# A change to a kernel

A Trainium2 kernel in raw Bass. Each change is traced through the code before it is run; then its result is given, and at the end why.

## The inputs

The reference program's inputs, by name, type and shape:

~~~text
L0_attn_x: float32 [16, 256, 128]
L0_attn_gamma_in: float32 [128]
L0_attn_Wq: float32 [128, 1024]
L0_attn_Wk: float32 [128, 1024]
L0_attn_Wv: float32 [128, 1024]
L0_attn_gnn_w: float32 [2, 64, 64]
L0_attn_gnn_b: float32 [2, 64]
L0_attn_lin_w: float32 [64, 64]
L0_attn_lin_b: float32 [64]
L0_attn_Wo: float32 [1024, 128]
L0_attn_gamma_out: float32 [128]
L0_ffn_norm_weight: float32 [128]
L0_ffn_router_weight: float32 [8, 128]
L0_ffn_gate_up_weight: float32 [8, 704, 128]
L0_ffn_down_weight: float32 [8, 128, 352]
L0_ffn_residual_alpha: float32 []
~~~

## The kernel

This version passes the check below. Parts that the changes do not touch are left out, as marked.

~~~python
from contextlib import ExitStack
import concourse.bass as bass
from concourse import mybir
P = 128
BATCHES, TOKENS, DIM = 16, 256, 128
HEADS, DHEAD = 16, 64
PAIRS = HEADS // 2
TILES = TOKENS // P
HD = HEADS * DHEAD
ALL = BATCHES * TOKENS
EXPERTS, HID = 8, 352
SORTED = BATCHES - 2
KEPT = BATCHES - SORTED
BT = KEPT * TILES
BLOCK = BT * P
CHOICES = 2
SIDE = TILES * CHOICES
ROOM = SORTED * TILES
STEPS = SORTED * SIDE + EXPERTS
UNROLL = 4
GROUPS = STEPS // UNROLL
SLOT_ROWS = (EXPERTS * ROOM + EXPERTS) * P
CLEAR = 8
CHUNKS = [(c, min(P, HID - c)) for c in range(0, HID, P)]
NC = len(CHUNKS)
EPS_LN, EPS_RMS = 1e-5, 1e-6
MASKED = -3.0e38
SCALE = DHEAD ** -0.5
f32, f32r, bf16, u32 = mybir.dt.float32, mybir.dt.float32r, mybir.dt.bfloat16, mybir.dt.uint32
ALU = mybir.AluOpType
ACT = mybir.ActivationFunctionType
X = mybir.AxisListType.X
assert STEPS % UNROLL == 0 and SLOT_ROWS % (CLEAR * P) == 0
class Signal:
    def __init__(self, sem, per):
        self.sem, self.per = sem, per
    def wait(self, engine, turn, k):
        engine.wait_ge(self.sem, turn * self.per + k)
def build_program(nc, x, wq, wk, wv, wvT, gnn_w, gnn_b, lin_wT, lin_b, wo, gamma_in, gamma_out,
# ... lines 40 to 42 left out
    def sb(name, shape, dt=f32, where=ctx):
        return where.enter_context(nc.sbuf_tensor(name, shape, dt))
    def sem(name):
        return ctx.enter_context(nc.semaphore(name))
    with ctx:
        bank = [ctx.enter_context(nc.psum_tensor(f"bank{i}", [P, 512], f32)) for i in range(8)]
# ... lines 49 to 108 left out
        def at(name, shape, dt=f32):
            return sb(name, shape, dt, attn)
# ... lines 111 to 184 left out
        d_max = Signal(sem("d_max"), 2 * PAIRS)
        a_exp = Signal(sem("a_exp"), 2 * PAIRS)
        d_e = Signal(sem("d_e"), PAIRS)
        d_w = Signal(sem("d_w"), PAIRS)
# ... lines 189 to 191 left out
        s_d, a_d = Signal(sem("s_d"), PAIRS), Signal(sem("a_d"), PAIRS)
# ... lines 193 to 195 left out
        s_f1, d_z1 = Signal(sem("s_f1"), PAIRS), Signal(sem("d_z1"), PAIRS)
# ... lines 197 to 207 left out
        s_pre = Signal(sem("s_pre"), 1)
        d_pl = Signal(sem("d_pl"), 6)
        z_free = Signal(sem("z_free"), 16 * SIDE)
        w_clear, d_tab, k_row, k_eq = sem("w_clear"), sem("d_tab"), sem("k_row"), sem("k_eq")
# ... lines 212 to 223 left out
        def xt(t):
            return slice(t * P, (t + 1) * P)
        def tokens(b):
            return bass.ds(b * TILES, TILES)
        SMALL_ALL = 17 * 16
        POWERS = (3, 9, 13)
        NORMED = 14
        GAP, ONE_HOT = 3, 7
        TABLES = 11
        LOGITS, PLACES = slice(0, TILES * EXPERTS), slice(0, (SIDE + 1) * EXPERTS)
        KEPT_Z = STEPS - 4
        LATE = 2
        def step(g, i):
            return g * UNROLL + i
        def live(g, i):
            return not isinstance(g, int) or 0 <= step(g, i) < STEPS
        def turn(g, i):
            return g + i // UNROLL, i % UNROLL
        def at_step(g, i):
            return bass.ds(step(g, i), 1)
        block = ctx.enter_context(nc.Block())
        @block.sync
        def _(sp):
# ... lines 247 to 276 left out
            def rows_of(regs, g):
                if isinstance(g, int) and not 0 <= g < GROUPS:
                    return None
                sp.load(regs, step_row[0:1, bass.ds(g * UNROLL, UNROLL)])
                return [sp.snap(r, min_val=0, max_val=SLOT_ROWS - P) for r in regs]
            def load(g, i, row):
                if live(g, i - UNROLL):
                    s_tz.wait(sp, step(g, i - UNROLL), 1)
                sp.dma_start(zin[:, i, :], slots[bass.ds(row, P), :]).then_inc(w_zin[i].sem, 16)
            def store(g, i, row):
                d_zout.wait(sp, step(g, i), 1)
                sp.dma_start(slots[bass.ds(row, P), :], zout[:, i, :]).then_inc(w_zout[i].sem, 16)
            def sorted_group(g):
                into, back = rows_of(load_reg, g), rows_of(store_reg, g - LATE)
                for i in range(UNROLL):
                    if into is not None:
                        load(g, i, into[i])
                    if back is not None:
                        store(g - LATE, i, back[i])
# ... lines 296 to 312 left out
        def _(pool):
# ... lines 314 to 339 left out
            def deviation(b, step, d_step):
                d_ln.wait(pool, b, d_step)
                nc.gpsimd.tensor_tensor(rstd[:, :], ve[:, :], half[:, 0:TILES], ALU.pow).then_inc(p_ln.sem, 1)
            def graph(b, n):
                s = n % 3
                d_w.wait(pool, b, n + 1)
                nc.gpsimd.tensor_tensor(ea[:, s], ea[:, s],
                                        wgt[:, s, 0:2].unsqueeze(2).to_broadcast([P, 2, P]), ALU.mult)
                nc.gpsimd.tensor_tensor(eb[:, s], eb[:, s],
                                        wgt[:, s, 2:4].unsqueeze(2).to_broadcast([P, 2, 2 * P]),
                                        ALU.mult).then_inc(p_g.sem, 1)
                nc.gpsimd.tensor_tensor(deg[:, s], den[:, s, :].unsqueeze(2).to_broadcast([P, 4, DHEAD]),
                                        rs[:, s, :].unsqueeze(2).to_broadcast([P, 4, DHEAD]),
                                        ALU.mult).then_inc(p_deg.sem, 1)
            def token_power(p, i):
                d_st.wait(pool, p, POWERS[i])
                nc.gpsimd.tensor_tensor(rs4[:, :], ve4[:, :], half[:, :], ALU.pow).then_inc(p_st.sem, 1)
            def scatter(p, c):
                nc.gpsimd.indirect_dma_start(slots, bass.IndirectOffsetOnAxis(ap=row_now[:, c:c + 1], axis=0),
                                             z4[:, c % TILES, :], None).then_inc(z_free.sem, 16)
            def phase2(b, before, after):
                if before is not None:
                    token_power(before, 0)
                if after is not None:
                    deviation(after, 0, 3)
                if before is not None:
                    token_power(before, 1)
                if after is not None:
                    deviation(after, 1, 7)
                if before is not None:
                    token_power(before, 2)
            def phase1(b, before):
                for n in range(PAIRS):
                    if before is not None and n == PAIRS - 3:
                        d_pl.wait(pool, before, 6)
                    graph(b, n)
                    if before is not None and n == PAIRS - 3:
                        scatter(before, 0)
                    if before is not None and n >= PAIRS - 3:
                        scatter(before, n - (PAIRS - 4))
                if before is not None:
                    z_free.wait(pool, before, z_free.per)
# ... lines 382 to 407 left out
        def _(pe):
            def product(o, st, mo, first, last, **more):
                nc_mm = nc.tensor.matmul
                return nc_mm(o, st, mo, start=first, stop=last, **more)
            def product3(o, st_hi, st_lo, mo_hi, mo_lo, first=True, last=True, **more):
                product(o, st_hi, mo_lo, first, False, **more)
                product(o, st_lo, mo_hi, False, False, **more)
                return product(o, st_hi, mo_hi, False, last, **more)
            def prepare_weights():
                pe.wait_ge(k_pool, 3)
                pe.wait_ge(w_w, 5 * 16)
                pe.wait_ge(w_small, SMALL_ALL)
                for g in range(PAIRS):
                    mm = product(bank[2 + g // 4][:, (g % 4) * P:(g % 4 + 1) * P], linT[:, :], wo_sb[:, g, :], True, True)
                mm.then_inc(k_pe, 1)
                for g in range(PAIRS):
                    mm = product(bank[4][:, 0:P], wvt[:, g, :], wo_sb[:, g, :], g == 0, g == PAIRS - 1)
                for g in range(PAIRS):
                    mm = product(bank[5][:, 0:1], wo_sb[:, g, :], lb[:, :], g == 0, g == PAIRS - 1)
                mm.then_inc(k_pe, 1)
            def x_transposed(b):
                d_ln.wait(pe, b, 8)
                for t in range(TILES):
                    mm = nc.tensor.transpose(bank[6][:, xt(t)], xn[:, t, :], ident[:, :])
                mm.then_inc(s_xt.sem, 1)
            def values(b, c, earlier):
                t, h = c // 2, c % 2
                if earlier is not None:
                    (d_z1, a_g1, a_g1, d_z2)[c].wait(pe, earlier, (PAIRS, PAIRS - 1, PAIRS, PAIRS - 1)[c])
                cols = slice(h * 512, (h + 1) * 512)
                product3(bank[1 + c][:, :], xt_hi[:, xt(t)], xt_lo[:, xt(t)],
                         v_hi[:, cols], v_lo[:, cols]).then_inc(s_v.sem, 1)
            def queries_keys(b, n):
                if n == 0:
                    a_xt.wait(pe, b, 1)
                    d_xt.wait(pe, b, 1)
                else:
                    a_qk.wait(pe, b, n)
                cols = slice(n * P, (n + 1) * P)
                product3(bank[0][:, 0:TOKENS], w_hi[:, 0, cols], w_lo[:, 0, cols], xt_hi[:, :], xt_lo[:, :])
                product3(bank[0][:, TOKENS:], w_hi[:, 1, cols], w_lo[:, 1, cols],
                         xt_hi[:, :], xt_lo[:, :]).then_inc(s_qk.sem, 1)
            def scores(b, n):
# ... lines 451 to 453 left out
                else:
                    a_exp.wait(pe, b, 2 * n - 1)
                q, k = qT[:, n % 2], kT[:, n % 2]
                product(bank[1][:, 0:2 * P], ident_bf[:, :], mask[:, :, :], True, False)
                product(bank[1][:, 0:2 * P], q[:, xt(0)], k[:, :, xt(0)], False, True).then_inc(s_s.sem, 1)
                if n >= 1:
                    a_exp.wait(pe, b, 2 * n)
                sb1 = bank[2][:, :].rearrange("p (h j) -> p h j", h=2)
                product(sb1[:, :, xt(1)], ident_bf[:, :], mask[:, :, :], True, False, skip_group_check=True)
                product(bank[2][:, :], q[:, xt(1)], k[:, :, :], False, True,
                        skip_group_check=True).then_inc(s_s.sem, 1)
            def transposes(b, n):
                s = n % 3
                p_g.wait(pe, b, n + 1)
                if n >= 1:
                    a_gt.wait(pe, b, n)
                else:
                    a_v.wait(pe, b, 4)
                for a in range(2):
                    nc.tensor.transpose(bank[3][:, a * TOKENS:a * TOKENS + P], ea[:, s, a, :], ident[:, :])
                    nc.tensor.transpose(bank[3][:, a * TOKENS + P:(a + 1) * TOKENS], eb[:, s, a, 0:P], ident[:, :])
                for a in range(2):
                    mm = nc.tensor.transpose(bank[4][:, a * P:(a + 1) * P], eb[:, s, a, P:], ident[:, :])
                mm.then_inc(s_t.sem, 1)
            def mixed(o, left, n):
                for tile, moving, cols in ((0, gt0, slice(0, TOKENS)), (1, gt1, slice(P, TOKENS))):
                    for a in range(2):
                        rows = slice(a * DHEAD, (a + 1) * DHEAD)
                        mm = product(o[rows, cols], left(tile, a), moving[:, n, a, :], tile == 0,
                                     tile == 1, skip_group_check=True)
                return mm
            def differences(b, n):
                a_gt.wait(pe, b, n + 1)
                if n == 0:
                    a_v.wait(pe, b, 4)
                else:
                    a_d.wait(pe, b, n)
                mixed(bank[5][:, 0:TOKENS], lambda t, a: vnat[:, t, n * P + a * DHEAD:n * P + (a + 1) * DHEAD], n)
                for t in range(TILES):
                    mm = nc.tensor.transpose(bank[5][:, TOKENS + t * P:TOKENS + (t + 1) * P],
                                             vnat[:, t, n * P:(n + 1) * P], ident[:, :])
                mm.then_inc(s_d.sem, 1)
            def degrees(b, n):
                p_deg.wait(pe, b, n + 1)
                if n >= 1:
                    d_a.wait(pe, b, n)
                for t in range(TILES):
                    mm = nc.tensor.transpose(
                        bank[6][:, xt(t)],
                        deg[:, n % 3, 2 * t:2 * t + 2, :].rearrange("p a c -> p (a c)"), ident[:, :])
                mm.then_inc(s_deg.sem, 1)
            def output_natural(b):
                d_yT.wait(pe, b, 1)
                for t in range(TILES):
                    mm = nc.tensor.transpose(bank[7][:, xt(t)], yT[:, xt(t)], ident[:, :])
                mm.then_inc(s_yn.sem, 1)
            def layer1(b, n):
                a_d.wait(pe, b, n + 1)
                if n >= 2:
                    d_z1.wait(pe, b, n - 1)
                product(bank[n % 2][:, 0:TOKENS], gw[:, 0, :], gvT[:, n, :], True, True).then_inc(s_f1.sem, 1)
            def layer2_in(b, n):
                a_f1.wait(pe, b, n + 1)
                if n >= 2:
                    a_g1.wait(pe, b, n - 1)
                for t in range(TILES):
                    mm = product(bank[2 + n % 2][:, xt(t)], f1T[:, n % 4, xt(t)], gw[:, 1, :], True, True)
                mm.then_inc(s_g1.sem, 1)
            def layer2(b, n):
                a_g1.wait(pe, b, n + 1)
                if n >= 2:
                    d_z2.wait(pe, b, n - 1)
                mixed(bank[4 + n % 2][:, 0:TOKENS],
                      lambda t, a: g1[:, n % 2, t, a * DHEAD:(a + 1) * DHEAD], n).then_inc(s_h2.sem, 1)
            def output_start(b, before):
                if before is not None:
                    d_y.wait(pe, before, 1)
                product3(bank[7][:, 0:TOKENS], cy_hi[:, :], cy_lo[:, :], xt_hi[:, :], xt_lo[:, :], last=False)
            def output_graph(b, n):
                a_f2.wait(pe, b, n + 1)
                product(bank[7][:, 0:TOKENS], lwo[:, n, :], f2T[:, n % 2, :], False, False)
            def output_attended(b, pairs):
                if pairs[0] == 0:
                    d_a.wait(pe, b, PAIRS)
                for n in pairs:
                    mm = product(bank[7][:, 0:TOKENS], wo_sb[:, n, :], aT[:, n, :], False, n == PAIRS - 1)
                if n == PAIRS - 1:
                    mm.then_inc(s_y.sem, 1)
            HALVES = (range(0, PAIRS // 2), range(PAIRS // 2, PAIRS))
            def phase1(b, before, tokens_of=None):
                for n in range(PAIRS + 2):
                    if n == PAIRS + 1:
                        layer1(b, 1)
                        if tokens_of is not None:
                            d_pl.wait(pe, tokens_of, 3)
                        output_start(b, before)
                    if n >= 2:
                        transposes(b, n - 2)
                    if n + 1 < PAIRS:
                        queries_keys(b, n + 1)
                    if n < PAIRS:
                        scores(b, n)
                    if tokens_of is not None:
                        if n == 1:
                            logits(tokens_of, bank[6])
                        if n == 2:
                            d_ch.wait(pe, tokens_of, 1)
                        if n == 4:
                            d_y.wait(pe, before, 1)
                            places(tokens_of)
                    if n == 0 and before is not None:
                        output_graph(before, PAIRS - 1)
                    if n <= 1 and before is not None:
                        output_attended(before, HALVES[n])
                    if n == PAIRS:
                        layer1(b, 0)
                    if n == PAIRS + 1:
                        layer2_in(b, 0)
                    if n >= 2:
                        differences(b, n - 2)
                        degrees(b, n - 2)
                    if n == 2 and before is not None:
                        output_natural(before)
            def phase2(b, before, after):
                for n in range(2, PAIRS + 2):
                    if n < PAIRS:
                        layer1(b, n)
                    if n - 1 < PAIRS:
                        layer2_in(b, n - 1)
                    layer2(b, n - 2)
                    if n >= 3:
                        output_graph(b, n - 3)
                    if after is not None:
                        if n == 7:
                            d_a.wait(pe, b, PAIRS)
                            x_transposed(after)
                        if n == 8:
                            d_z1.wait(pe, b, PAIRS - 1)
                            queries_keys(after, 0)
                        if n == 9:
                            for c in range(4):
                                values(after, c, b)
                    if before is not None and n == 9:
                        if after is not None:
                            d_xt.wait(pe, after, 1)
                        else:
                            d_a.wait(pe, b, PAIRS)
                        tokens_transposed(before, bank[6])
            def tokens_transposed(p, o):
                d_st.wait(pe, p, NORMED)
                for t in range(TILES):
                    mm = nc.tensor.transpose(o[:, xt(t)], z4[:, t, :], ident[:, :])
                mm.then_inc(s_zt.sem, 1)
            def logits(p, o):
                a_zt.wait(pe, p, 1)
                for t in range(TILES):
                    mm = product(o[:, t * EXPERTS:(t + 1) * EXPERTS], zT[:, xt(t)], rtT[:, :], True, True)
                mm.then_inc(s_lg.sem, 1)
            def places(p):
                d_ch.wait(pe, p, ONE_HOT)
                o = bank[7][:, PLACES].rearrange("p (c e) -> p c e", e=EXPERTS)
                product(o, before_bf[:, :], eq_bf[:, :, :], True, False, skip_group_check=True)
                for c in range(SIDE):
                    mm = product(o[:, c + 1:, :], ones_bf[:, :],
                                 eq_bf[:, c:c + 1, :].to_broadcast([P, SIDE - c, EXPERTS]), False, c == SIDE - 1,
                                 skip_group_check=True)
                mm.then_inc(s_pre.sem, 1)
            expert_reg = [pe.alloc_register(f"expert{i}") for i in range(2 * UNROLL)]
            def load_experts(g):
                first = min(g, 1) if isinstance(g, int) else 1
                n = UNROLL * (1 + first)
                pe.load(expert_reg[:n], step_expert[0:1, bass.ds((g - first) * UNROLL, n)])
                e = [pe.snap(r, min_val=0, max_val=EXPERTS - 1) for r in expert_reg[:n]]
                return {i - first * UNROLL: v for i, v in enumerate(e)}
            def slots_transposed(g, i):
                if not live(g, i):
                    return
                q, s = turn(g, i)
                w_zin[s].wait(pe, q, 16)
                nc.tensor.transpose(bank[4][:, 0:P], zin[:, s, :], ident[:, :]).then_inc(s_tz.sem, 1)
            def sorted_gate_up(g, i, expert):
                if not live(g, i):
                    return
                j = step(g, i)
                e = expert[i]
                d_zlo.wait(pe, j, 1)
                if live(g, i - 2):
                    d_hid.wait(pe, step(g, i - 2), 1)
                def half_of(w, part):
                    return w[:, bass.ds(e, 1), part * HID:(part + 1) * HID].rearrange("p o h -> p (o h)")
                for part in range(2):
                    mm = product3(bank[2 * part + i % 2][:, 0:HID], sz_hi[:, i % 2, :], sz_lo[:, i % 2, :],
                                  half_of(gu_hi, part), half_of(gu_lo, part))
                    if part == 0:
                        mm.then_inc(s_gu.sem, 1)
                mm.then_inc(s_gu.sem, 1)
            def hidden_transposed(g, i):
                if not live(g, i):
                    return
                d_hid.wait(pe, step(g, i), 1)
                if live(g, i - 2):
                    a_ht.wait(pe, step(g, i - 2), 1)
                for c in range(NC):
                    mm = nc.tensor.transpose(bank[5 + i % 2][:, xt(c)], shid[:, i % 2, xt(c)], ident[:, :])
                mm.then_inc(s_ht.sem, 1)
            def sorted_down(g, i, expert):
                if not live(g, i):
                    return
                e = expert[i]
                a_ht.wait(pe, step(g, i), 1)
                if live(g, i - 1):
                    d_zout.wait(pe, step(g, i - 1), 1)
                for c in range(NC):
                    mm = product(bank[7][:, 0:DIM], shT[:, i % 2, c, :],
                                 dn[:, bass.ds(e, 1), c, :].rearrange("p o d -> p (o d)"), c == 0, c == NC - 1)
                mm.then_inc(s_down.sem, 1)
            def sorted_group(g):
                expert = load_experts(g)
                for i in range(UNROLL):
                    sorted_gate_up(g, i, expert)
                    if live(g, i + 1):
                        d_zlo.wait(pe, step(g, i + 1), 1)
                    kept_tokens(g, i)
                    slots_transposed(g, i + 2)
                    if isinstance(g, int) and g == 0 and i == 0:
                        output_natural(BATCHES - 1)
                        d_y.wait(pe, BATCHES - 1, 1)
# ... lines 681 to 683 left out
            def kept_tokens(g, i):
                if isinstance(g, int):
                    j = step(g, i)
                    if j == 1:
                        logits(BATCHES - 2, bank[4])
                        d_ch.wait(pe, BATCHES - 2, 1)
                    if j == KEPT_Z:
                        tokens_transposed(BATCHES - 1, bank[4])
                        a_zt.wait(pe, BATCHES - 1, 1)
                    if j == KEPT_Z + 1:
                        logits(BATCHES - 1, bank[4])
                        d_ch.wait(pe, BATCHES - 1, 1)
# ... lines 696 to 709 left out
            def gate_up(i):
                e, c = i // NC, i % NC
                at_, n = CHUNKS[c]
                for part, o, done in ((0, bank[i % 2], s_gt), (1, bank[2 + i % 2], s_up)):
                    cols = slice(part * HID + at_, part * HID + at_ + n)
                    if part == 0 and i >= 2:
                        pe.wait_ge(a_sg, i - 1)
                    if part == 1 and i >= 2:
                        pe.wait_ge(d_h, i - 1)
                    product3(o[0:n, :], gu_hi[:, e, cols], gu_lo[:, e, cols],
                             zt[:, 0, :], zt[:, 1, :]).then_inc(done, 1)
            def down(e):
                pe.wait_ge(d_h, (e + 1) * NC)
                if e >= 2:
                    pe.wait_ge(d_acc, e - 1)
                for t in range(BT):
                    for c, (_, n) in enumerate(CHUNKS):
                        mm = product(bank[4 + e % 2][:, xt(t)], hT[0:n, e % 2, c, xt(t)], dn[0:n, e, c, :],
                                     c == 0, c == NC - 1)
                mm.then_inc(s_dn, 1)
            def every_expert():
                pe.wait_ge(d_zt, 2 * KEPT)
                d_hid.wait(pe, STEPS, 0)
                for i in range(EXPERTS * NC):
                    gate_up(i)
                    if i == 0:
                        a_ht.wait(pe, STEPS, 0)
                        pe.wait_ge(d_comb, KEPT)
                    if i % NC == 0 and i > 0:
                        down(i // NC - 1)
                down(EXPERTS - 1)
# ... lines 741 to 755 left out
                output_attended(BATCHES - 1, half_)
            slots_transposed(0, 0)
            d_zlo.wait(pe, 0, 1)
            slots_transposed(0, 1)
            sorted_stage()
            every_expert()
        @block.scalar
        def _(act):
            def copy(o, i, **more):
                return nc.scalar.activation(o, i, ACT.Copy, **more)
            def prepare_weights():
                act.wait_ge(k_pe, 1)
                copy(lwo[:, 0:4, :], bank[2][:, :].rearrange("p (g n) -> p g n", g=4))
                copy(lwo[:, 4:8, :], bank[3][:, :].rearrange("p (g n) -> p g n", g=4))
                act.wait_ge(k_pe, 2)
                copy(yb[:, :], bank[5][:, 0:1]).then_inc(k_act, 1)
            def x_high(b, earlier):
                s_xt.wait(act, b, 1)
                if earlier is not None:
                    s_f1.wait(act, earlier, PAIRS)
                copy(xt_hi[:, :], bank[6][:, 0:TOKENS], scale=gin[:, :]).then_inc(a_xt.sem, 1)
            def values(b, c):
                s_v.wait(act, b, c + 1)
                t, h = c // 2, c % 2
                copy(vnat[:, t, h * 512:(h + 1) * 512], bank[1 + c][:, :]).then_inc(a_v.sem, 1)
            def queries_keys(b, n):
                s_qk.wait(act, b, n + 1)
                copy(qT[:, n % 2, :], bank[0][:, 0:TOKENS])
                for a in range(2):
                    rows = slice(a * DHEAD, (a + 1) * DHEAD)
                    done = copy(kT[rows, n % 2, a, :], bank[0][rows, TOKENS:], scale=SCALE)
                done.then_inc(a_qk.sem, 1)
            def exps(b, n, t):
                d_max.wait(act, b, 2 * n + 1 + t)
                s, width = n % 3, (t + 1) * P
                e = eb if t else ea
                for a in range(2):
                    i = 2 * t + a
                    done = nc.scalar.activation(e[:, s, a, :], bank[1 + t][:, a * width:(a + 1) * width], ACT.Exp,
                                                bias=nmax[:, s, i:i + 1], accum_out=ssum[:, s, i:i + 1])
                done.then_inc(a_exp.sem, 1)
            def graph(b, n):
                s_t.wait(act, b, n + 1)
                copy(gt0[:, n, :, :], bank[3][:, :].rearrange("p (a i) -> p a i", a=2))
                copy(gt1[:, n, :, :], bank[4][:, 0:2 * P].rearrange("p (a i) -> p a i", a=2)).then_inc(a_gt.sem, 1)
            def differences(b, n):
                s_d.wait(act, b, n + 1)
                copy(gvT[:, n, :], bank[5][:, 0:TOKENS])
                copy(vT[:, n, :], bank[5][:, TOKENS:]).then_inc(a_d.sem, 1)
            def gelu1(b, n):
                d_z1.wait(act, b, n + 1)
                nc.scalar.activation(f1T[:, n % 4, :], z1[:, n % 2, :], ACT.Gelu,
                                     bias=gb[:, 0:1]).then_inc(a_f1.sem, 1)
            def layer2_in(b, n):
                s_g1.wait(act, b, n + 1)
                copy(g1[:, n % 2, :, :],
                     bank[2 + n % 2][:, 0:TOKENS].rearrange("p (t d) -> p t d", t=TILES)).then_inc(a_g1.sem, 1)
            def gelu2(b, n):
                d_z2.wait(act, b, n + 1)
                nc.scalar.activation(f2T[:, n % 2, :], z2[:, n % 2, :], ACT.Gelu,
                                     bias=gb[:, 1:2]).then_inc(a_f2.sem, 1)
            def phase1(b, tokens_of=None):
                for n in range(PAIRS + 2):
                    if n >= 2:
                        graph(b, n - 2)
                    if n + 1 < PAIRS:
                        queries_keys(b, n + 1)
                    if n < PAIRS:
                        exps(b, n, 0)
                        exps(b, n, 1)
                    if n >= PAIRS:
                        gelu1(b, n - PAIRS)
                    if n >= 2:
                        differences(b, n - 2)
                    if tokens_of is not None and n == 2:
                        shares_ratio(tokens_of)
            def phase2(b, before, after):
                layer2_in(b, 0)
                for n in range(2, PAIRS + 2):
                    if n < PAIRS:
                        gelu1(b, n)
                    if n - 1 < PAIRS:
                        layer2_in(b, n - 1)
                    if n == 8 and after is not None:
                        x_high(after, b)
                    if after is not None and n == 9:
                        queries_keys(after, 0)
                    gelu2(b, n - 2)
                    if after is not None and n == 9:
                        for c in range(4):
                            values(after, c)
                    if before is not None and n == 9:
                        tokens_transposed(before, bank[6])
            def tokens_transposed(p, o):
                s_zt.wait(act, p, 1)
                copy(zT[:, :], o[:, 0:TOKENS], scale=normw[:, :]).then_inc(a_zt.sem, 1)
            def shares_ratio(p):
                d_ch.wait(act, p, GAP)
                nc.scalar.activation(ratio[:, :], gap[:, :], ACT.Exp, scale=-1.0).then_inc(a_ratio.sem, 1)
            def slots_high(g, i):
                if not live(g, i):
                    return
                s_tz.wait(act, step(g, i), 1)
                if live(g, i - 2):
                    s_gu.wait(act, 2 * step(g, i - 2), 2)
                copy(sz_hi[:, i % 2, :], bank[4][:, 0:P], scale=normw[:, :]).then_inc(a_zh.sem, 1)
            def silu(g, i):
                if not live(g, i):
                    return
                s_gu.wait(act, 2 * step(g, i), 1)
                if live(g, i - 2):
                    d_hid.wait(act, step(g, i - 2), 1)
                nc.scalar.activation(ssg[:, i % 2, :], bank[i % 2][:, 0:HID], ACT.Silu).then_inc(a_silu.sem, 1)
            def hidden_transposed(g, i):
                if not live(g, i):
                    return
                s_ht.wait(act, step(g, i), 1)
                if live(g, i - 2):
                    s_down.wait(act, step(g, i - 2), 1)
                copy(shT[:, i % 2, :, :],
                     bank[5 + i % 2][:, 0:NC * P].rearrange("p (c n) -> p c n", c=NC)).then_inc(a_ht.sem, 1)
            def sorted_group(g):
                for i in range(UNROLL):
                    silu(g, i)
                    if isinstance(g, int) and step(g, i) == KEPT_Z:
                        tokens_transposed(BATCHES - 1, bank[4])
                    slots_high(g, i + 2)
                    hidden_transposed(g, i - 1)
                    if isinstance(g, int) and step(g, i) == 4:
                        shares_ratio(BATCHES - 2)
            def sorted_stage():
                slots_high(0, 0)
                slots_high(0, 1)
                for g in range(2):
                    sorted_group(g)
                with act.Fori(2, GROUPS - 1) as g:
                    sorted_group(g)
                sorted_group(GROUPS - 1)
                hidden_transposed(GROUPS, -1)
            def every_expert():
                for i in range(EXPERTS * NC):
                    n = CHUNKS[i % NC][1]
                    act.wait_ge(s_gt, i + 1)
                    if i >= 2:
                        act.wait_ge(d_h, i - 1)
                    nc.scalar.activation(sg[0:n, i % 2, :], bank[i % 2][0:n, :], ACT.Silu).then_inc(a_sg, 1)
            act.wait_ge(w_small, SMALL_ALL)
            act.wait_ge(k_pool, 2)
            prepare_weights()
            x_high(0, None)
            queries_keys(0, 0)
            for c in range(4):
                values(0, c)
            phase1(0)
            phase2(0, None, 1)
            phase1(1)
            with act.Fori(1, BATCHES - 1) as b:
                phase2(b, b - 1, b + 1)
                phase1(b + 1, b - 1)
            phase2(BATCHES - 1, BATCHES - 2, None)
            sorted_stage()
            shares_ratio(BATCHES - 1)
            every_expert()
        @block.vector
        def _(dve):
            V = nc.vector
            def prepare_weights():
                dve.wait_ge(k_pool, 3)
                V.tensor_copy(ident_bf[:, :], ident[:, :])
                V.tensor_copy(before_bf[:, :], before_f[:, :])
                for a in range(2):
                    V.tensor_copy(mask[:, a, :], maskf[:, :])
                dve.wait_ge(w_w, 5 * 16)
                V.tensor_copy(v_hi[:, :], raw[:, 2, :])
# ... lines 930 to 937 left out
                dve.wait_ge(k_pe, 2)
                V.tensor_copy(cy_hi[:, :], bank[4][:, 0:P]).then_inc(k_dve, 1)
                dve.wait_ge(k_dve, 3)
                V.tensor_tensor(cy_lo[:, :], bank[4][:, 0:P], cy_hi[:, :].bitcast(f32),
                                ALU.subtract).then_inc(k_dve, 1)
                dve.wait_ge(k_act, 1)
                dve.wait_ge(w_small, SMALL_ALL)
                dve.wait_ge(k_dve, 4)
                V.tensor_scalar(alph[:, :], alph[:, :], -0.5, 2.0, ALU.max, ALU.min).then_inc(k_dve, 1)
            def wait_ahead(signal, turn, k):
                signal.wait(dve, turn, k)
                V.memset(hold[:, :], 0.0)
            def stats(b, src, step):
                for t in range(TILES):
                    done = V.bn_stats(stat[:, t, :], src(t))
                done.then_inc(d_ln.sem, 1)
            def aggregate(b, step):
                wait_ahead(d_ln, b, step)
                for t in range(TILES):
                    done = V.bn_aggr(mv_[:, t, :], stat[:, t, :])
                done.then_inc(d_ln.sem, 1)
                d_ln.wait(dve, b, step + 1)
                V.tensor_scalar(ve[:, :], mv_[:, :, 1], EPS_LN, None, ALU.add).then_inc(d_ln.sem, 1)
            def normalise(b, step, power, o, src):
                p_ln.wait(dve, b, power)
                for t in range(TILES):
                    done = V.tensor_scalar(o[:, t, :], src(t), mv_[:, t, 0:1], rstd[:, t:t + 1],
                                           ALU.subtract, ALU.mult)
                done.then_inc(d_ln.sem, 1)
            def x_tile(b):
                return lambda t: x_all[:, bass.ds(b * TILES + t, 1), :].rearrange("p o d -> p (o d)")
            def norm_step(b, i):
                if i == 0:
                    stats(b, x_tile(b), 0)
                if i == 1:
                    aggregate(b, 1)
                if i == 2:
                    normalise(b, 3, 1, xh, x_tile(b))
                if i == 3:
                    wait_ahead(d_ln, b, 4)
                    stats(b, lambda t: xh[:, t, :], 4)
                if i == 4:
                    aggregate(b, 5)
                if i == 5:
                    normalise(b, 7, 2, xn, lambda t: xh[:, t, :])
            def x_low(b):
                a_xt.wait(dve, b, 1)
                V.scalar_tensor_tensor(xt_lo[:, :], bank[6][:, 0:TOKENS], gin[:, :],
                                       xt_hi[:, :].bitcast(f32), ALU.mult, ALU.subtract).then_inc(d_xt.sem, 1)
            def maxima(b, n, t):
                s_s.wait(dve, b, 2 * n + 1 + t)
                width = (t + 1) * P
                V.tensor_reduce(nmax[:, n % 3, 2 * t:2 * t + 2],
                                bank[1 + t][:, 0:2 * width].rearrange("p (a j) -> p a j", a=2), X, ALU.max,
                                negate=True).then_inc(d_max.sem, 1)
            def adjacency(b, n):
                s = n % 3
                a_exp.wait(dve, b, 2 * n + 2)
                V.reciprocal(rs[:, s, :], ssum[:, s, :])
                for a in range(2):
                    V.scalar_tensor_tensor(ea[:, s, a, :], ident[:, :], ssum[:, s, a:a + 1], ea[:, s, a, :],
                                           ALU.mult, ALU.max, accum_out=den[:, s, a:a + 1])
                for a in range(2):
                    done = V.scalar_tensor_tensor(eb[:, s, a, :], idw[:, :], ssum[:, s, 2 + a:3 + a],
                                                  eb[:, s, a, :], ALU.mult, ALU.max,
                                                  accum_out=den[:, s, 2 + a:3 + a])
                done.then_inc(d_e.sem, 1)
                d_e.wait(dve, b, n + 1)
                V.reciprocal(wgt[:, s, :], den[:, s, :]).then_inc(d_w.sem, 1)
            def difference(b, n):
                a_d.wait(dve, b, n + 1)
                V.tensor_tensor(dT[:, :], gvT[:, n, :], vT[:, n, :], ALU.subtract).then_inc(d_d.sem, 1)
            def attended(b, n):
                d_d.wait(dve, b, n + 1)
                s_deg.wait(dve, b, n + 1)
                V.tensor_tensor(aT[:, n, :], bank[6][:, 0:TOKENS], dT[:, :], ALU.mult).then_inc(d_a.sem, 1)
            def output_bias(b):
                s_y.wait(dve, b, 1)
                V.tensor_scalar(yT[:, :], bank[7][:, 0:TOKENS], yb[:, :], None, ALU.add).then_inc(d_yT.sem, 1)
            def output_kept(b):
                s_yn.wait(dve, b, 1)
                V.tensor_copy(y_all[:, tokens(b), :],
                              bank[7][:, 0:TOKENS].rearrange("p (t d) -> p t d", t=TILES)).then_inc(d_y.sem, 1)
            def phase1(b, before, tokens_of=None):
                for n in range(PAIRS + 2):
                    if n >= 3:
                        difference(b, n - 3)
                        attended(b, n - 3)
                    if 0 <= n - 1 < PAIRS:
                        adjacency(b, n - 1)
                    if n < PAIRS:
                        maxima(b, n, 0)
                        maxima(b, n, 1)
                    if n == 2 and before is not None:
                        output_bias(before)
                    if n == 3 and before is not None:
                        output_kept(before)
                    if tokens_of is not None:
                        routing(tokens_of, n)
                    if n >= PAIRS:
                        layer1_out(b, n - PAIRS)
                        if before is not None:
                            norm_tokens(before, n - PAIRS)
                difference(b, PAIRS - 1)
                attended(b, PAIRS - 1)
            def layer1_out(b, n):
                s_f1.wait(dve, b, n + 1)
                V.tensor_tensor(z1[:, n % 2, :], bank[n % 2][:, 0:TOKENS], vT[:, n, :], ALU.add).then_inc(d_z1.sem, 1)
            def layer2_out(b, n):
                s_h2.wait(dve, b, n + 1)
                V.tensor_tensor(z2[:, n % 2, :], bank[4 + n % 2][:, 0:TOKENS], f1T[:, n % 4, :],
                                ALU.add).then_inc(d_z2.sem, 1)
            def phase2(b, before, after):
                for n in range(2, PAIRS + 2):
                    if n < PAIRS:
                        layer1_out(b, n)
                    if n == 8 and after is not None:
                        x_low(after)
                    layer2_out(b, n - 2)
                    if after is not None:
                        norm_step(after, n - 2)
                    else:
                        split_gate_up(n - 2)
                        step_table(n - 2)
                    if before is not None:
                        for i in NORM_STEPS[n - 2]:
                            norm_tokens(before, i)
            NORM_STEPS = ((2, 3), (4, 5), (6,), (7, 8), (9, 10), (), (11,), ())
            def split_gate_up(e):
                dve.wait_ge(w_gu[e % 2], 16 * (e // 2 + 1))
                V.tensor_copy(gu_hi[:, e, :], raw_gu[:, e % 2, :]).then_inc(k_gu, 1)
                dve.wait_ge(k_gu, 2 * e + 1)
                V.tensor_tensor(gu_lo[:, e, :], raw_gu[:, e % 2, :], gu_hi[:, e, :].bitcast(f32),
                                ALU.subtract).then_inc(k_gu, 1)
            class Steps:
                def __init__(self, steps, turn, n):
                    self.steps, self.turn, self.n = steps, turn, n
                def done(self, ins):
                    self.n += 1
                    ins.then_inc(self.steps.sem, 1)
                def ready(self):
                    self.steps.wait(dve, self.turn, self.n)
                def ready_ahead(self):
                    wait_ahead(self.steps, self.turn, self.n)
            def norm_tokens(p, step):
                now = tokens(p)
                x1 = x_all[:, now, :]
                def tile(whole, t):
                    return whole[:, bass.ds(p * TILES + t, 1), :].rearrange("p o d -> p (o d)")
                def moments(src, s):
                    if s.n:
                        s.ready_ahead()
                    for t in range(TILES):
                        last = V.bn_stats(st4[:, t, :], tile(src, t))
                    s.done(last)
                def variances(s):
                    s.ready_ahead()
                    for t in range(TILES):
                        last = V.bn_aggr(mv4[:, t, :], st4[:, t, :])
                    s.done(last)
                    s.ready()
                    s.done(V.tensor_scalar(ve4[:, :], mv4[:, :, 1], EPS_LN, None, ALU.add))
                def normalised(src, s, power):
                    p_st.wait(dve, p, power)
                    for t in range(TILES):
                        last = V.tensor_scalar(t4[:, t, :], tile(src, t), mv4[:, t, 0:1], rs4[:, t:t + 1],
                                               ALU.subtract, ALU.mult)
                    s.done(last)
                if step == 0:
                    d_y.wait(dve, p, 1)
                    V.memset(hold[:, :], 0.0)
                    moments(y_all, Steps(d_st, p, 0))
                elif step == 1:
                    variances(Steps(d_st, p, 1))
                elif step == 2:
                    normalised(y_all, Steps(d_st, p, 3), 1)
                elif step == 3:
                    s = Steps(d_st, p, 4)
# ... lines 1116 to 1176 left out
                    def w(r):
                        return share[:, bass.ds(p, 1), r, :].rearrange("p o t -> p (o t)")
# ... lines 1179 to 1188 left out
            def place_tokens(p):
                s_pre.wait(dve, p, 1)
                pre = bank[7][:, PLACES].rearrange("p (c e) -> p c e", e=EXPERTS)
                s = Steps(d_pl, p, 0)
                s.done(V.tensor_tensor(place[:, :, :], pre[:, 0:SIDE, :],
                                       next_row[:, :].unsqueeze(1).to_broadcast([P, SIDE, EXPERTS]), ALU.add))
# ... lines 1195 to 1202 left out
                s.done(V.tensor_copy(row_now[:, :], row_f[:, :]))
                assert s.n == d_pl.per
            def routing(p, n):
                if n in (1, 2):
                    choose(p, n - 1, bank[6])
                if n == 3:
                    choose(p, 2)
                if n == 5:
                    place_tokens(p)
            def step_table(i):
                each = [P, STEPS, EXPERTS]
                def then(ins):
                    ins.then_inc(d_tab, 1)
                if i == 0:
                    d_pl.wait(dve, SORTED, 0)
                    then(V.tensor_tensor(used[:, :], next_row[:, :], first_row[:, :], ALU.subtract))
                    dve.wait_ge(d_tab, 1)
# ... lines 1220 to 1249 left out
            def slots_low(g, i):
                if not live(g, i):
                    return
                a_zh.wait(dve, step(g, i), 1)
                V.scalar_tensor_tensor(sz_lo[:, i % 2, :], bank[4][:, 0:P], normw[:, :],
                                       sz_hi[:, i % 2, :].bitcast(f32), ALU.mult, ALU.subtract).then_inc(d_zlo.sem, 1)
            def sorted_hidden(g, i):
                if not live(g, i):
                    return
                s_gu.wait(dve, 2 * step(g, i), 2)
                a_silu.wait(dve, step(g, i), 1)
                if live(g, i - 2):
                    s_ht.wait(dve, step(g, i - 2), 1)
                V.tensor_tensor(shid[:, i % 2, 0:HID], bank[2 + i % 2][:, 0:HID], ssg[:, i % 2, :],
                                ALU.mult).then_inc(d_hid.sem, 1)
            def slots_out(g, i):
                if not live(g, i):
                    return
                q, s = turn(g, i)
                s_down.wait(dve, step(g, i), 1)
                if live(g, i - UNROLL):
                    w_zout[s].wait(dve, q, 0)
                V.tensor_copy(zout[:, s, :], bank[7][:, 0:DIM]).then_inc(d_zout.sem, 1)
            def kept_split(p):
                m = p - SORTED
                cols = slice(m * TOKENS, (m + 1) * TOKENS)
                a_zt.wait(dve, p, 1)
                V.tensor_copy(zt[:, 0, cols], zT[:, :]).then_inc(d_zt, 1)
                dve.wait_ge(d_zt, 2 * m + 1)
                V.tensor_tensor(zt[:, 1, cols], zT[:, :], zt[:, 0, cols].bitcast(f32), ALU.subtract).then_inc(d_zt, 1)
            def kept_weights(p):
                m = p - SORTED
                d_ch.wait(dve, p, d_ch.per)
                for r in range(CHOICES):
                    last = V.tensor_tensor(eq[:, r, :, :], eq[:, r, :, :],
                                           share[:, p, r, :].unsqueeze(2).to_broadcast([P, TILES, EXPERTS]), ALU.mult)
                last.then_inc(k_eq, 1)
                dve.wait_ge(k_eq, m + 1)
                V.tensor_tensor(comb[:, m * TILES:(m + 1) * TILES, :], eq[:, 0, :, :], eq[:, 1, :, :],
                                ALU.add).then_inc(d_comb, 1)
            def sorted_group(g):
                for i in range(UNROLL):
                    sorted_hidden(g, i)
                    if isinstance(g, int) and step(g, i) == 1:
                        choose(BATCHES - 2, 0, bank[4])
                    if isinstance(g, int) and step(g, i) == KEPT_Z + 1:
                        choose(BATCHES - 1, 0, bank[4])
                    slots_low(g, i + 2)
                    if isinstance(g, int) and g == 0 and i == 0:
                        output_kept(BATCHES - 1)
                    slots_out(g, i - 2)
# ... lines 1301 to 1332 left out
            def hidden(i):
                e, c = i // NC, i % NC
                n = CHUNKS[c][1]
                dve.wait_ge(a_sg, i + 1)
                dve.wait_ge(s_up, i + 1)
                if c == 0 and e >= 2:
                    dve.wait_ge(s_dn, e - 1)
                V.tensor_tensor(hT[0:n, e % 2, c, :], bank[2 + i % 2][0:n, :], sg[0:n, i % 2, :],
                                ALU.mult).then_inc(d_h, 1)
            def add_expert(e):
                dve.wait_ge(s_dn, e + 1)
                if e > 0:
                    dve.wait_ge(d_acc, e)
                for t in range(BT):
                    src = x_all[:, ROOM + t, :] if e == 0 else acc[:, t, :]
                    last = V.scalar_tensor_tensor(acc[:, t, :], bank[4 + e % 2][:, xt(t)], comb[:, t, e:e + 1], src,
                                                  ALU.mult, ALU.add)
                last.then_inc(d_acc, 1)
            def finish(q):
                dve.wait_ge(w_got[q % UNROLL], 2 * 16 * (q // UNROLL + 1))
                b, t = q // TILES, q % TILES
                for r in range(CHOICES):
                    if r > 0:
                        dve.wait_ge(d_fin, 2 * q + r)
                    V.scalar_tensor_tensor(x_all[:, q, :], got[:, q % UNROLL, r, :], share[:, b, r, t:t + 1],
                                           x_all[:, q, :], ALU.mult, ALU.add).then_inc(d_fin, 1)
            def every_expert():
                q = 0
                for i in range(EXPERTS * NC):
                    hidden(i)
                    if i % NC == 1 and i > NC:
                        add_expert(i // NC - 1)
                    if i >= 3:
                        finish(q)
                        q += 1
                add_expert(EXPERTS - 1)
                for q in range(q, ROOM):
                    finish(q)
# ... lines 1371 to 1387 left out
def kernel(**inputs):
# ... lines 1389 to 1401 left out
    args = {n: nc.dram_tensor(f"in_{n}", v.shape, f32, kind="ExternalInput").ap() for n, v in given.items()}
    slots = nc.dram_tensor("slots", (SLOT_ROWS, DIM), f32, kind="Internal").ap()
    out = nc.dram_tensor("out", (ALL, DIM), f32, kind="ExternalOutput").ap()
# ... lines 1405 to 1408 left out
~~~

## The check

Each version is built for the chip and then run in the instruction-level simulator with its race detector on. The run must end, and the outputs must be finite and agree with the reference within bounds. A version can fail by a data race, a semaphore race, a deadlock, NaN or inf, wrong values, a read of memory that it has not written, or a refusal by the build. The simulator fills memory that was never written with NaN and refuses most reads of bytes that still belong to an earlier tile.

## Change 1, to the kernel above

~~~diff
--- before.py
+++ after.py
@@ -543,10 +543,7 @@
             def phase1(b, before, tokens_of=None):
                 for n in range(PAIRS + 2):
                     if n == PAIRS + 1:
-                        layer1(b, 1)
-                        if tokens_of is not None:
-                            d_pl.wait(pe, tokens_of, 3)
-                        output_start(b, before)
+                        layer2_in(b, 0)
                     if n >= 2:
                         transposes(b, n - 2)
                     if n + 1 < PAIRS:
@@ -567,8 +564,13 @@
                         output_attended(before, HALVES[n])
                     if n == PAIRS:
                         layer1(b, 0)
+                        a_exp.wait(pe, b, 2 * PAIRS - 1)
+                        layer1(b, 1)
+                        if tokens_of is not None:
+                            d_pl.wait(pe, tokens_of, 3)
+                        output_start(b, before)
                     if n == PAIRS + 1:
-                        layer2_in(b, 0)
+                        layer1(b, 2)
                     if n >= 2:
                         differences(b, n - 2)
                         degrees(b, n - 2)
@@ -576,7 +578,7 @@
                         output_natural(before)
             def phase2(b, before, after):
                 for n in range(2, PAIRS + 2):
-                    if n < PAIRS:
+                    if 2 < n < PAIRS:
                         layer1(b, n)
                     if n - 1 < PAIRS:
                         layer2_in(b, n - 1)
@@ -587,10 +589,9 @@
                         if n == 7:
                             d_a.wait(pe, b, PAIRS)
                             x_transposed(after)
-                        if n == 8:
+                        if n == 9:
                             d_z1.wait(pe, b, PAIRS - 1)
                             queries_keys(after, 0)
-                        if n == 9:
                             for c in range(4):
                                 values(after, c, b)
                     if before is not None and n == 9:
@@ -838,10 +839,9 @@
                         layer2_in(b, n - 1)
                     if n == 8 and after is not None:
                         x_high(after, b)
+                    gelu2(b, n - 2)
                     if after is not None and n == 9:
                         queries_keys(after, 0)
-                    gelu2(b, n - 2)
-                    if after is not None and n == 9:
                         for c in range(4):
                             values(after, c)
                     if before is not None and n == 9:
@@ -1020,13 +1020,15 @@
                               bank[7][:, 0:TOKENS].rearrange("p (t d) -> p t d", t=TILES)).then_inc(d_y.sem, 1)
             def phase1(b, before, tokens_of=None):
                 for n in range(PAIRS + 2):
+                    if 0 <= n - 1 < PAIRS:
+                        adjacency(b, n - 1)
                     if n >= 3:
                         difference(b, n - 3)
-                        attended(b, n - 3)
-                    if 0 <= n - 1 < PAIRS:
-                        adjacency(b, n - 1)
                     if n < PAIRS:
                         maxima(b, n, 0)
+                    if n >= 3:
+                        attended(b, n - 3)
+                    if n < PAIRS:
                         maxima(b, n, 1)
                     if n == 2 and before is not None:
                         output_bias(before)
~~~

### Trace

1. Hunks, in order.
 - PE `phase1`, n==9 head: `layer1(b,1)`, `d_pl.wait`, `output_start` replaced by `layer2_in(b,0)` (bank 2, a_f1, s_g1).
 - PE n==8: after `layer1(b,0)`, adds `a_exp.wait(pe, b, 2 * PAIRS - 1)`, `layer1(b,1)` (bank 1), the d_pl wait, `output_start` (bank 7).
 - PE n==9 later: `layer1(b,2)` (bank 0).
 - PE `phase2`: `2 < n < PAIRS`; `queries_keys(after,0)` moves from n==8 to n==9.
 - ACT `phase2`: `gelu2` precedes `queries_keys`.
 - DVE `phase1`: adjacency first, then difference, `maxima(n,0)`, attended, `maxima(n,1)`; buffers rs, den, wgt, dT, banks 1, 2, 6.

2. Does `layer1(b,1)` overwrite bank 1 too early? Its last readers are `maxima(b,7,0)` and `exps(b,7,0)`. The new wait is a_exp >= 15, the increment of `exps(b,7,0)`, which itself waited `d_max` 15. Both reads have completed. The input gvT[1] is covered by `a_d.wait(pe, b, n + 1)`, value 2. Bank 0 for `layer1(b,0)` has its old position.

3. Can that wait block for ever? `exps(b,7,0)` needs `maxima(b,7,0)`, which needs `scores(b,7)`, issued at PE n=7. On DVE, n=7 first runs `adjacency(b,6)` (a_exp 14) and `difference(b,4)` (a_d 5, from ACT n=6 and PE n=6). None needs PE n=8.

4. `output_start` at n=8 writes bank 7, holding the `places` result. The `d_pl.wait(pe, tokens_of, 3)` moved with it, as did its internal `d_y.wait`. `place_tokens` runs at DVE n=5 after `places` at PE n=4, so both waits can be met. No printed line touches bank 7 between the new and old positions. Some lines of `place_tokens` are left out; the printed read of `pre` is its first counted step, below 3.

5. Is bank 2 free for `layer2_in(b,0)` before `transposes(b,7)`? The last reader is `exps(b,7,1)`. Formerly the p_g wait of pair 7 also stood in front. Now `a_f1.wait(pe, b, 1)` needs `gelu1(b,0)`, which needs d_z1 >= 1, from `layer1_out(b,0)` at DVE n=8. That follows `adjacency(b,7)`, whose wait is a_exp >= 2*7+2 = 16. The chain includes the exp read, and the exp included the maxima read.

6. Could that a_f1 wait deadlock, with `transposes(b,7)` behind it? ACT n=8 runs `graph(b,6)` (s_t 7, PE n=8), then `gelu1(b,0)`. DVE n=8 needs a_exp 16, a_d 6, s_deg 6 and s_f1 1. All come from PE n=8 or earlier; `degrees(b,5)` was at PE n=7. It proceeds.

7. `layer1(b,2)` writes bank 0 after `d_z1.wait(pe, b, 1)`, so `layer1_out(b,0)` has read it. The later `layer1_out(b,2)` overwrites z1[0], which `gelu1(b,0)` reads. What protects that? PE waited a_f1 >= 1 in `layer2_in(b,0)` at the head of n=9, before issuing `layer1(b,2)`; s_f1 3 carries it to DVE. In phase2, n=2 issues `layer2_in(b,1)` (a_f1 2) before `layer1(b,3)` at n=3, guarding z1[1]. Indices 0..7 are each issued once, so s_f1 still reaches 8 per batch.

8. DVE: `adjacency(b,n-1)` now precedes `attended(b,n-3)`. Slot (n-1)%3 of rs, den and wgt was read by Pool `graph(b,n-4)`. One guard that remains is `attended(b,n-4)` in the previous trip: s_deg >= n-3, hence degrees through n-4, hence p_deg n-3, whose deg product is that graph's last instruction. For n=4, `adjacency(b,3)` reuses slot 0; `attended(b,0)` at n=3 waited s_deg 1. For n=8, slot 1 of pair 4 is covered by s_deg 5 at n=7. Exactly enough, including the first trips, since the prior batch ended with s_deg 8.

9. The same ordering covers the deg slots. Pool `graph(b,n)` waits d_w n+1, from adjacency(n), issued after attended(n-3), so `degrees(b,n-3)` has finished reading deg[n%3]. It is exactly enough here too.

10. Is dT or nmax disturbed? One difference and one attended still alternate, with `d_d.wait` before the read. `adjacency(b,n-1)` still precedes `maxima(b,n,0)`, so a_exp 2n covers nmax and bank 1. `attended(b,n-3)` between the maxima needs `degrees(b,n-3)` from PE n-1, which needs only attended(n-4); no cycle.

11. phase2 n=9: `queries_keys(after,0)` keeps `d_z1.wait(pe, b, PAIRS - 1)`, so `layer1_out(b,6)` has freed bank 0. xt_hi is rewritten only after s_f1 8, later than `output_start(b)` on PE; PE matmuls complete in program order, as the Trainium skill says under "TensorE: Matmul & The Clock Gate". ACT `gelu2(b,7)` needs `layer2(b,7)`, which PE issues before `queries_keys` at n=9. ACT then serves queries and values in PE's order.

12. With `after` None the final phase2 skips this block, and layer indices 3..7 remain. Partly hidden `scores` and `prepare_weights` are not altered. No operand or allocation is new.

13. No fault was found. The riskiest new access is adjacency's early write of rs/den/wgt; `s_deg.wait(dve, b, n + 1)` in the preceding trip's `attended` closes it. The forecast is a pass.

Verdict before the run: it passes the check (chance of passing: 90 in 100).

### Result

The version passed the check.

## Why change 1 passed

A near version failed with a data race:

~~~text
PsumBankConflict: PSUM bank conflict (core 0): PE WRITE(bank1) and the earlier Activation READ(bank1) both use PSUM bank 1, partitions 0-31, and nothing orders them: the earlier instruction is Activation instruction #84 and engine PE is only synchronized with Activation instructions through #82.
Prior Instruction I-3620 : ACT Activation out=[dt.float32@ea_set+384:[[768, 128], [1, 128]], dt.float32@ssum_set+5:[[12, 128], [1, 1]]] in=[dt.float32@bank1_set+128:[[512, 128], [1, 128]], dt.float32@nmax_set+5:[[12, 128], [1, 1]], 1, 0] func=ActivationFunctionType.Exp  update:S[a_exp]++1
[cut]
~~~

From that version to this one:

~~~diff
--- before.py
+++ after.py
@@ -565,4 +565,5 @@
                     if n == PAIRS:
                         layer1(b, 0)
+                        a_exp.wait(pe, b, 2 * PAIRS - 1)
                         layer1(b, 1)
                         if tokens_of is not None:
~~~

The access at risk is `layer1(b, 1)`, which now runs at PE n == 8, before `differences(b, 6)`. It writes bank 1, which `exps(b, 7, 0)` is the last to read. `a_exp.wait(pe, b, 2 * PAIRS - 1)` asks for 15, the increment on the second activation of `exps(b, 7, 0)`, and that call waited for `maxima(b, 7, 0)`.

The near version lacks just that line. Its message names Activation #84 reading bank1 at +128 with nmax and ssum at +5: slot 1, a = 1, t = 0. Counting the printed ACT instructions of batch 0, #84 is the second activation of `exps(0, 7, 0)`, and #82 is the last copy of `graph(0, 5)`, whose a_gt 6 PE had awaited. The cut message does not print the PE instruction, but `layer1(0, 1)` is the only write of bank 1 that PE issues between its first wait for a_gt 6 and its wait for a_gt 7.

Before the change, `layer1(b, 1)` stood at n == 9, after `differences(b, 6)` had waited a_gt 7. That comes from `graph(b, 6)`, which ACT issues after `exps(b, 7, 1)`, on a queue the PSUM page calls strict FIFO.

The deciding rule, that two engines must be ordered on one bank and quadrant, comes from the message and the PSUM page, which says the chip raises an error there.

The trace in hindsight. The forecast was right. Step 2 decided it: a_exp 15 covers both bank 1 readers, and the near run shows that wait is needed. One false step, with its conclusion intact: step 10 says `degrees(b,n-3)` "needs only attended(n-4)", but it also waits p_deg n-2, which comes from `graph(b,n-3)` and so from `adjacency(b,n-3)`, two trips earlier on DVE; no cycle arises. Step 4 rests partly on left-out lines of `place_tokens`. The pass settles, in the simulator, the doubts on deadlock in steps 3 and 6 and on slot reuse in steps 8 and 9; no run on a chip is shown.

To carry over. When a matmul moves to an earlier trip, list the waits it used to follow on PE, and check that each last reader of its PSUM bank on another engine is still covered by a wait ahead of it.
